# Raw-engine post-norm decoder layer (self-attention, cross-attention, top-2 capacity MoE): two-stream software pipeline with hand-written semaphores, in fp32

A Trainium2 kernel in raw Bass, reviewed for correctness before it was run.

## The reference

~~~python
import numpy as np
import jax
import jax.numpy as jnp
def _softmax(x, axis=-1):
    return jax.nn.softmax(x, axis=axis)
def _gelu(x):
    return jax.nn.gelu(x, approximate=True)
def _silu(x):
    return jax.nn.silu(x)
def _sigmoid(x):
    return jax.nn.sigmoid(x)
def _layernorm(x, axis=-1, eps=1e-05):
    m = jnp.mean(x, axis=axis, keepdims=True)
    v = jnp.var(x, axis=axis, keepdims=True)
    return (x - m) / jnp.sqrt(v + eps)
def _scatter_add(tgt, idx, src, axis=0):
    return tgt.at[idx].add(src)
def _segment_sum(src, seg, n):
    return jax.ops.segment_sum(src, seg, n)
kernel_name = 'mk_decoder_postln_d1_seqx_r8_b4d205'
def setup_inputs(seed: int=0):
    np.random.seed(seed)
    _w = jnp.asarray
    def _rec_inputs():
        import jax
        import jax.numpy as jnp
        _rk = jax.random.key(seed)
        x = -0.0002928 + 1 * jax.random.normal(jax.random.fold_in(_rk, 1), (32, 64, 128), jnp.float32)
        _lenS = 64 - jax.random.randint(jax.random.fold_in(_rk, 7), (32,), 0, max(1, 64 // 4) + 1, jnp.int32)
        _lenS2 = 64 - jax.random.randint(jax.random.fold_in(_rk, 8), (32,), 0, max(1, 64 // 4) + 1, jnp.int32)
        _ctx_1024P = jax.random.normal(jax.random.fold_in(_rk, 11), (32, 16, 128), jnp.float32)
        _ctx_1024c = jax.random.dirichlet(jax.random.fold_in(_rk, 511), 0.3 * jnp.ones((16,), jnp.float32), (32, 64))
        _ctx_1024t = jnp.einsum('bsk,bkd->bsd', _ctx_1024c, _ctx_1024P)
        _ctx_1024t = _ctx_1024t * jax.lax.rsqrt(jnp.mean(jnp.square(_ctx_1024t)) + 1e-12) * 0.953939
        ctx_1024 = -1.39393e-06 + 0.999914 * (_ctx_1024t + 0.3 * jax.random.normal(jax.random.fold_in(_rk, 611), (32, 64, 128), jnp.float32))
        return (x, ctx_1024)
    x, ctx_1024 = _rec_inputs()
    def _L0_attn_setup():
        import jax, jax.numpy as jnp
        import numpy as np
        EPS = 1e-06
        N_HEADS = 16
        def _stable_softmax(x):
            x_max = jax.lax.stop_gradient(jnp.max(x, axis=-1, keepdims=True))
            exp_x = jnp.exp(jnp.clip(x - x_max, -50.0, 50.0))
            return exp_x / (jnp.sum(exp_x, axis=-1, keepdims=True) + EPS)
        key = jax.random.key(seed)
        k1, k2, k3 = jax.random.split(key, 3)
        B, S, D = (2, 256, 128)
        x = jax.random.normal(k1, (B, S, D), dtype=jnp.float32)
        Wqkv = jax.random.normal(k2, (3 * D, D), dtype=jnp.float32) * 0.02
        Wout = jax.random.normal(k3, (D, D), dtype=jnp.float32) * (0.02 / np.sqrt(2))
        return {'x': x, 'Wqkv': Wqkv, 'Wout': Wout}
    _L0_attn_all = _L0_attn_setup()
    _L0_attn_in = {k: v for k, v in _L0_attn_all.items() if k in ('Wqkv', 'Wout')}
    del _L0_attn_all
    def _L0_xattn_setup():
        import jax, jax.numpy as jnp
        import numpy as np
        DIM = 128
        N_HEADS = 16
        HEAD_DIM = DIM // N_HEADS
        B, N, M = (2, 256, 256)
        key = jax.random.key(seed)
        ks = jax.random.split(key, 10)
        s = 1.0 / np.sqrt(DIM)
        return {'x1': jax.random.normal(ks[0], (B, N, DIM), dtype=jnp.float32), 'x2': jax.random.normal(ks[1], (B, M, DIM), dtype=jnp.float32), 'Wq': jax.random.normal(ks[2], (DIM, DIM), dtype=jnp.float32) * s, 'bq': jnp.zeros((DIM,), dtype=jnp.float32), 'Wk': jax.random.normal(ks[3], (DIM, DIM), dtype=jnp.float32) * s, 'bk': jnp.zeros((DIM,), dtype=jnp.float32), 'Wv': jax.random.normal(ks[4], (DIM, DIM), dtype=jnp.float32) * s, 'bv': jnp.zeros((DIM,), dtype=jnp.float32), 'Wo': jax.random.normal(ks[5], (DIM, DIM), dtype=jnp.float32) * s, 'bo': jnp.zeros((DIM,), dtype=jnp.float32)}
    _L0_xattn_all = _L0_xattn_setup()
    _L0_xattn_in = {k: v for k, v in _L0_xattn_all.items() if k in ('Wq', 'bq', 'Wk', 'bk', 'Wv', 'bv', 'Wo', 'bo')}
    del _L0_xattn_all
    def _L0_ffn_setup():
        import jax, jax.numpy as jnp
        import numpy as np
        K = 2
        CAP_FACTOR = 1.25
        key = jax.random.key(seed)
        ks = jax.random.split(key, 6)
        B, T, C, H, E = (8, 256, 128, 512, 8)
        return {'x': jax.random.normal(ks[0], (B, T, C), dtype=jnp.float32), 'Wr': jax.random.normal(ks[1], (C, E), dtype=jnp.float32) * 0.02, 'W1': jax.random.normal(ks[2], (E, C, H), dtype=jnp.float32) * 0.02, 'b1': jax.random.normal(ks[3], (E, H), dtype=jnp.float32) * 0.02, 'W2': jax.random.normal(ks[4], (E, H, C), dtype=jnp.float32) * 0.02, 'b2': jax.random.normal(ks[5], (E, C), dtype=jnp.float32) * 0.02}
    _L0_ffn_all = _L0_ffn_setup()
    _L0_ffn_in = {k: v for k, v in _L0_ffn_all.items() if k in ('Wr', 'W1', 'b1', 'W2', 'b2')}
    del _L0_ffn_all
    return {'x': x, 'ctx_1024': ctx_1024, 'L0_attn_Wqkv': _L0_attn_in['Wqkv'], 'L0_attn_Wout': _L0_attn_in['Wout'], 'L0_xattn_Wq': _L0_xattn_in['Wq'], 'L0_xattn_bq': _L0_xattn_in['bq'], 'L0_xattn_Wk': _L0_xattn_in['Wk'], 'L0_xattn_bk': _L0_xattn_in['bk'], 'L0_xattn_Wv': _L0_xattn_in['Wv'], 'L0_xattn_bv': _L0_xattn_in['bv'], 'L0_xattn_Wo': _L0_xattn_in['Wo'], 'L0_xattn_bo': _L0_xattn_in['bo'], 'L0_ffn_Wr': _L0_ffn_in['Wr'], 'L0_ffn_W1': _L0_ffn_in['W1'], 'L0_ffn_b1': _L0_ffn_in['b1'], 'L0_ffn_W2': _L0_ffn_in['W2'], 'L0_ffn_b2': _L0_ffn_in['b2']}
def reference(x, ctx_1024, L0_attn_Wqkv, L0_attn_Wout, L0_xattn_Wq, L0_xattn_bq, L0_xattn_Wk, L0_xattn_bk, L0_xattn_Wv, L0_xattn_bv, L0_xattn_Wo, L0_xattn_bo, L0_ffn_Wr, L0_ffn_W1, L0_ffn_b1, L0_ffn_W2, L0_ffn_b2):
    import jax
    import jax.numpy as jnp
    def _L0_attn_ref(x, Wqkv, Wout):
        import jax, jax.numpy as jnp
        import numpy as np
        EPS = 1e-06
        N_HEADS = 16
        def _stable_softmax(x):
            x_max = jax.lax.stop_gradient(jnp.max(x, axis=-1, keepdims=True))
            exp_x = jnp.exp(jnp.clip(x - x_max, -50.0, 50.0))
            return exp_x / (jnp.sum(exp_x, axis=-1, keepdims=True) + EPS)
        B, S, D = x.shape
        H = N_HEADS
        Dh = D // H
        scale = 1.0 / np.sqrt(Dh)
        qkv = (x @ Wqkv.T).reshape(B, S, 3, H, Dh)
        qkv = jnp.transpose(qkv, (2, 0, 3, 1, 4))
        q, k, v = (qkv[0], qkv[1], qkv[2])
        scores = jnp.einsum('bhqd,bhkd->bhqk', q, k) * scale
        attn = _stable_softmax(scores)
        out = jnp.einsum('bhqk,bhkd->bhqd', attn, v)
        out = jnp.transpose(out, (0, 2, 1, 3)).reshape(B, S, D)
        return out @ Wout.T
    def _L0_xattn_ref(x1, x2, Wq, bq, Wk, bk, Wv, bv, Wo, bo):
        import jax, jax.numpy as jnp
        import numpy as np
        DIM = 128
        N_HEADS = 16
        HEAD_DIM = DIM // N_HEADS
        B, N, M = (2, 256, 256)
        b, n, _ = x1.shape
        m = x2.shape[1]
        q = x1 @ Wq.T + bq
        k = x2 @ Wk.T + bk
        v = x2 @ Wv.T + bv
        q = q.reshape(b, n, N_HEADS, HEAD_DIM).transpose(0, 2, 1, 3)
        k = k.reshape(b, m, N_HEADS, HEAD_DIM).transpose(0, 2, 1, 3)
        v = v.reshape(b, m, N_HEADS, HEAD_DIM).transpose(0, 2, 1, 3)
        scale = 1.0 / jnp.sqrt(jnp.asarray(HEAD_DIM, dtype=q.dtype))
        scores = jnp.einsum('bhnd,bhmd->bhnm', q, k) * scale
        attn = jax.nn.softmax(scores, axis=-1)
        o = jnp.einsum('bhnm,bhmd->bhnd', attn, v)
        o = o.transpose(0, 2, 1, 3).reshape(b, n, DIM)
        return o @ Wo.T + bo
    def _L0_ffn_ref(x, Wr, W1, b1, W2, b2):
        import jax, jax.numpy as jnp
        import numpy as np
        K = 2
        CAP_FACTOR = 1.25
        B, T, C = x.shape
        E = Wr.shape[1]
        capacity = int(T / E * CAP_FACTOR)
        probs = jax.nn.softmax(x @ Wr, axis=-1)
        topk_probs, topk_experts = jax.lax.top_k(probs, K)
        S = T * K
        e_flat = topk_experts.reshape(B, S)
        p_flat = topk_probs.reshape(B, S)
        x_rep = jnp.repeat(x, K, axis=1)
        onehot = jax.nn.one_hot(e_flat, E, dtype=jnp.int32)
        pos_all = jnp.cumsum(onehot, axis=1) - onehot
        pos = jnp.take_along_axis(pos_all, e_flat[..., None], axis=-1)[..., 0]
        keep = pos < capacity
        pos_c = jnp.minimum(pos, capacity - 1)
        b_idx = jnp.broadcast_to(jnp.arange(B)[:, None], (B, S))
        buf = jnp.zeros((E, B, capacity, C), dtype=x.dtype)
        buf = buf.at[e_flat, b_idx, pos_c].add(x_rep * keep[..., None].astype(x.dtype))
        h = jax.nn.relu(jnp.einsum('ebnc,ech->ebnh', buf, W1) + b1[:, None, None, :])
        y = jnp.einsum('ebnh,ehc->ebnc', h, W2) + b2[:, None, None, :]
        y_tok = y[e_flat, b_idx, pos_c]
        y_tok = y_tok * keep[..., None].astype(x.dtype) * p_flat[..., None]
        out = y_tok.reshape(B, T, K, C).sum(axis=2)
        return out
    x = _layernorm(x + _L0_attn_ref(x, L0_attn_Wqkv, L0_attn_Wout), axis=-1)
    x = _layernorm(x + _L0_xattn_ref(x, ctx_1024, L0_xattn_Wq, L0_xattn_bq, L0_xattn_Wk, L0_xattn_bk, L0_xattn_Wv, L0_xattn_bv, L0_xattn_Wo, L0_xattn_bo), axis=-1)
    x = _layernorm(x + _L0_ffn_ref(x, L0_ffn_Wr, L0_ffn_W1, L0_ffn_b1, L0_ffn_W2, L0_ffn_b2), axis=-1)
    return x
_drawn_inputs = setup_inputs
def setup_inputs(seed=0):
    import zlib
    import numpy as np
    out = dict(_drawn_inputs(seed))
    spreads = {'L0_xattn_bq': (0.0, 0.335),
     'L0_xattn_bk': (0.0, 0.8),
     'L0_xattn_bv': (0.0, 0.1),
     'L0_xattn_bo': (0.0, 0.1)}
    factors = {'L0_attn_Wqkv': 8.0,
     'L0_attn_Wout': 8.0,
     'L0_ffn_Wr': 5.007,
     'L0_ffn_W1': 5.738,
     'L0_ffn_b1': 8.0,
     'L0_ffn_W2': 4.682,
     'L0_ffn_b2': 8.0}
    for name, (base, spread) in spreads.items():
        noise = np.random.default_rng([zlib.crc32(name.encode()), seed]).standard_normal(out[name].shape)
        drawn = base * np.exp(spread * noise) if base else spread * noise
        out[name] = jnp.asarray(drawn.astype(out[name].dtype))
    for name, factor in factors.items():
        out[name] = (out[name] * factor).astype(out[name].dtype)
    return out
~~~

## The kernel

A first version; none has passed the check yet.

The kernel runs the whole decoder layer on one core, with batch elements taken in 16 pairs. Self-attention (A) and cross-attention (B) run as two staggered streams, and each trip handles head A of unit i, tail A of i-1, head B of i-2 and tail B of i-3. Masked Q/K layouts and block-diagonal V with a ones column turn the 16 small heads into full-width matmuls. Routing, dispatch, experts and combine then use one-hot slot matrices, with double buffers for weights and pair tiles. Inputs load in an early group (`first_in`) and a late group (`rest_in`).

~~~python
from contextlib import ExitStack
import concourse.bass as bass
from concourse import mybir
import numpy as np
F32 = mybir.dt.float32
ALU = mybir.AluOpType
ACT = mybir.ActivationFunctionType
AX = mybir.AxisListType
P = 128
BATCH, SEQ, D = 32, 64, 128
PAIRS = BATCH // 2
HEADS, DH = 16, 8
SCALE = 1.0 / float(np.sqrt(DH))
SOFTMAX_EPS = 1e-6
CLIP_FLOOR = float(np.exp(-50.0))
LN_EPS = 1e-5
E = 8
FF = 512
FJ = FF // P
TOPK = 2
CAP = int(SEQ / E * 1.25)
PSLOT = 2 * CAP
ESLOT = PAIRS * PSLOT
DSLOT = E * PSLOT
BSLOT = E * CAP
A, B = 0, 1
def need(eng, sem, count):
    if isinstance(count, int) and count <= 0:
        return
    eng.wait_ge(sem, count)
def capped(n):
    return min(n, PAIRS) if isinstance(n, int) else n
def pipeline(eng, iteration):
    def run(i):
        live = lambda u: not isinstance(u, int) or 0 <= u < PAIRS
        units = (i, i - 2, i - 1, i - 3)
        iteration(*[u if live(u) else None for u in units])
    for i in range(3):
        run(i)
    with eng.Fori(3, PAIRS) as i:
        run(i)
    for i in range(PAIRS, PAIRS + 3):
        run(i)
def decoder_kernel(nc, t_in, out):
    with ExitStack() as ctx:
        def sb(name, shape):
            return ctx.enter_context(nc.sbuf_tensor(name, shape, F32))
        def sem(name):
            return ctx.enter_context(nc.semaphore(name))
        def sem2(name):
            return [sem(name + "_self"), sem(name + "_cross")]
        xT = sb("xT", [P, PAIRS * P])
        cT = sb("cT", [P, PAIRS * P])
        xnat = sb("xnat", [P, PAIRS, D])
        x1b_all = sb("x1b_all", [P, PAIRS, D])
        x2_all = sb("x2_all", [P, PAIRS, D])
        logits = sb("logits", [P, PAIRS, E])
        ident = sb("ident", [P, P])
        hmask = sb("hmask", [P, 4, SEQ])
        before = sb("before", [P, P])
        rank = sb("rank", [P, E])
        slotno = sb("slotno", [P, PSLOT])
        wq = [sb("wq_self", [P, D]), sb("wq_cross", [P, D])]
        wk = [sb("wk_self", [P, D]), sb("wk_cross", [P, D])]
        wv = [sb("wv_self", [P, D]), sb("wv_cross", [P, D])]
        wo = [sb("wo_self", [P, 2, D]), sb("wo_cross", [P, 2, D])]
        wo_full = sb("wo_full", [P, D])
        bias = sb("bias", [P, 4])
        bo_row = sb("bo_row", [1, D])
        ones_row = sb("ones_row", [1, P])
        bv_cols = sb("bv_cols", [P, P])
        bo_all = sb("bo_all", [P, D])
        wr = sb("wr", [P, E])
        b1 = sb("b1", [P, E, FJ])
        b2 = sb("b2", [P, E])
        mhalf = sb("mhalf", [P, 1])
        xs = [sb(f"xs{n}", [P, 2, 2, SEQ]) for n in (A, B)]
        x1T = sb("x1T", [P, 2, SEQ])
        QZ = [sb(f"QZ{n}", [P, 2, 4, SEQ]) for n in (A, B)]
        KM = [sb(f"KM{n}", [P, 2, 4, SEQ]) for n in (A, B)]
        VB = [sb(f"VB{n}", [P, 2, 2, 2, 2, 18]) for n in (A, B)]
        MX = [sb(f"MX{n}", [P, 2, 8]) for n in (A, B)]
        PZ = [sb(f"PZ{n}", [P, 2, 8, SEQ]) for n in (A, B)]
        PT = [sb(f"PT{n}", [P, 2, 4, P]) for n in (A, B)]
        DEN = [sb(f"DEN{n}", [P, 8, 2]) for n in (A, B)]
        REC = [sb(f"REC{n}", [P, 8, 2]) for n in (A, B)]
        ON = [sb(f"ON{n}", [P, 8, 2, 8]) for n in (A, B)]
        OT = [sb(f"OT{n}", [P, 2, SEQ]) for n in (A, B)]
        R = [sb(f"R{n}", [P, D]) for n in (A, B)]
        ST = [sb(f"ST{n}", [P, 6]) for n in (A, B)]
        MV = [sb(f"MV{n}", [P, 2]) for n in (A, B)]
        VE = [sb(f"VE{n}", [P, 1]) for n in (A, B)]
        RS = [sb(f"RS{n}", [P, 1]) for n in (A, B)]
        XN = [sb(f"XN{n}", [P, D]) for n in (A, B)]
        x2T = sb("x2T", [P, P])
        rmax = sb("rmax", [P, PAIRS])
        rz = sb("rz", [P, PAIRS, E])
        prob = sb("prob", [P, PAIRS, E])
        pick = [sb(f"pick{k}", [P, PAIRS, E]) for k in range(TOPK)]
        cand = sb("cand", [P, PAIRS, E])
        chosen = sb("chosen", [P, PAIRS, E])
        gate = sb("gate", [P, PAIRS, E])
        place = sb("place", [P, PAIRS, E])
        disp = sb("disp", [P, PAIRS, E, PSLOT])
        gdisp = sb("gdisp", [P, PAIRS, E, PSLOT])
        x2s = [sb(f"x2s{n}", [P, D]) for n in range(2)]
        buf = sb("buf", [P, E, ESLOT])
        yexp = sb("yexp", [P, E, ESLOT])
        w1 = [sb(f"w1_{n}", [P, FF]) for n in range(2)]
        w2 = [sb(f"w2_{n}", [P, FJ, D]) for n in range(2)]
        HT = [sb(f"HT{n}", [P, FJ, ESLOT]) for n in range(2)]
        yg_in = [sb(f"yg_in{n}", [P, 4, BSLOT]) for n in range(2)]
        yg = [sb(f"yg{n}", [P, 4, P]) for n in range(2)]
        res = [sb(f"res{n}", [P, D]) for n in range(2)]
        bank = [ctx.enter_context(nc.psum_tensor(f"bank{n}", [P, 512], F32)) for n in range(8)]
        S_bank = [bank[0], bank[1]]
        PT_bank = [bank[2], bank[3]]
        QV_bank = bank[4]
        K_bank = bank[5]
        O_bank = bank[6]
        Y_bank = bank[7]
        first_in, rest_in, out_done = sem("first_in"), sem("rest_in"), sem("out_done")
        w_in = [sem("w_in0"), sem("w_in1")]
        zero_ready, ones_ready, bv_ready = sem("zero_ready"), sem("ones_ready"), sem("bv_ready")
        bo_sum, bo_ready = sem("bo_sum"), sem("bo_ready")
        xs_ready = sem2("xs_ready")
        qv_done, k_done = sem2("qv_done"), sem2("k_done")
        qz_ready, vb_ready, km_ready = sem2("qz_ready"), sem2("vb_ready"), sem2("km_ready")
        s_done, mx_ready, z_ready, p_ready = sem2("s_done"), sem2("mx_ready"), sem2("z_ready"), sem2("p_ready")
        t_done, pt_ready, pv_done = sem2("t_done"), sem2("pt_ready"), sem2("pv_done")
        den_ready, rec_ready, on_ready = sem2("den_ready"), sem2("rec_ready"), sem2("on_ready")
        ot_done, ot_ready, y_done = sem2("ot_done"), sem2("ot_ready"), sem2("y_done")
        r_ready, st_ready, mv_ready, ve_ready = sem2("r_ready"), sem2("st_ready"), sem2("mv_ready"), sem2("ve_ready")
        rs_ready, xn_ready, xt_done, xt_ready = sem2("rs_ready"), sem2("xn_ready"), sem2("xt_done"), sem2("xt_ready")
        x1b_ready, x2_kept, lg_done, lg_ready = sem("x1b_ready"), sem("x2_kept"), sem("lg_done"), sem("lg_ready")
        ye_done = [sem("ye_done0"), sem("ye_done1")]
        h_done, h_ready_act, h_ready_dve = sem("h_done"), sem("h_ready_act"), sem("h_ready_dve")
        y_ready = [sem("yexp_ready0"), sem("yexp_ready1")]
        x2s_ready = [sem("x2s_ready0"), sem("x2s_ready1")]
        d_done = [sem("d_done0"), sem("d_done1")]
        buf_ready = [sem("buf_ready0"), sem("buf_ready1")]
        ygin_ready = [sem("ygin_ready0"), sem("ygin_ready1")]
        ygt_done = [sem("ygt_done0"), sem("ygt_done1")]
        yg_ready = [sem("yg_ready0"), sem("yg_ready1")]
        c_done = [sem("c_done0"), sem("c_done1")]
        fr_ready, fst, fmv = [sem("fr0"), sem("fr1")], [sem("fst0"), sem("fst1")], [sem("fmv0"), sem("fmv1")]
        fve, frs, res_ready = [sem("fve0"), sem("fve1")], [sem("frs0"), sem("frs1")], [sem("res0"), sem("res1")]
        router, rz_ready, rexp_ready = sem("router"), sem("rz_ready"), sem("rexp_ready")
        chosen_ready, pos_done, disp_ready, gdisp_ready = sem("chosen_ready"), sem("pos_done"), sem("disp_ready"), sem("gdisp_ready")
        def headed(ap, n):
            return ap.unsqueeze(1).broadcast_to([ap.shape[0], n, *ap.shape[1:]])
        xt_view = [t[:, :].rearrange("p (u b k) -> p u b k", b=2, k=SEQ) for t in (xT, cT)]
        O_view = O_bank[:, 0:288].rearrange("p (n g h d) -> p n g h d", n=8, g=2, h=2)
        block = ctx.enter_context(nc.Block())
        @block.sync
        def _(sp):
            def load(dst, name, s, view=None):
                src = t_in[name] if view is None else view
                sp.dma_start(dst, src).then_inc(s, 16)
                return 1
            half = PAIRS * P // 8
            n = load(xT[:, 0:half], "xT", first_in, t_in["xT"][:, 0:half])
            n += load(wq[A][:], "wq_self", first_in) + load(wk[A][:], "wk_self", first_in)
            n += load(wv[A][:], "wv_self", first_in) + load(hmask[:], "hmask", first_in)
            n += load(ident[:], "ident", first_in)
            assert n == FIRST
            n = load(wo[A][:], "wo_self", rest_in) + load(xnat[:], "xnat", rest_in)
            n += load(xT[:, half:], "xT", rest_in, t_in["xT"][:, half:])
            n += load(cT[:], "cT", rest_in)
            for dst, name in ((wq[B], "wq_cross"), (wk[B], "wk_cross"), (wv[B], "wv_cross"), (wo[B], "wo_cross"),
                              (wo_full, "wo_full"), (bias, "bias"), (bo_row, "bo_row"), (wr, "wr"), (b1, "b1"),
                              (b2, "b2"), (before, "before"), (rank, "rank"), (slotno, "slotno")):
                n += load(dst[:], name, rest_in)
            assert n == REST
            def weights(e, k):
                sp.dma_start(w1[k][:], t_in["w1"][bass.ds(e, 1)].rearrange("o c f -> c (o f)")).then_inc(w_in[k], 16)
                sp.dma_start(w2[k][:], t_in["w2"][bass.ds(e, 1)].rearrange("o (j p) c -> p (o j) c", p=P)).then_inc(w_in[k], 16)
            weights(0, 0)
            weights(1, 1)
            with sp.Fori(1, E // 2) as m:
                for k in range(2):
                    sp.wait_ge(ye_done[k], m)
                    weights(2 * m + k, k)
            with sp.Fori(0, PAIRS // 2) as m:
                for k in range(2):
                    sp.wait_ge(res_ready[k], m + 1)
                    sp.dma_start(out[bass.ds(2 * m + k, 1)].rearrange("o t c -> t (o c)"), res[k][:]).then_inc(out_done, 16)
            sp.wait_ge(out_done, 16 * PAIRS)
        @block.gpsimd
        def _(pool):
            for n in (A, B):
                nc.gpsimd.memset(QZ[n][:], 0.0)
                nc.gpsimd.memset(VB[n][:], 0.0)
            nc.gpsimd.memset(mhalf[:], -0.5)
            nc.gpsimd.memset(ones_row[:], 1.0).then_inc(zero_ready, 1)
            pool.wait_ge(zero_ready, 1)
            for hl in range(2):
                for n in (A, B):
                    ones = VB[n][:].rearrange("p b g l h (e j) -> p (b g l h) e j", e=2)
                    last = nc.gpsimd.memset(ones[64 * hl:64 * hl + 64, :, hl, DH:DH + 1], 1.0)
                last.then_inc(ones_ready, 1)
                pool.wait_ge(ones_ready, hl + 1)
            pool.wait_ge(rest_in, 16 * REST)
            nc.gpsimd.tensor_copy(bv_cols[:], bias[:, 2:3].broadcast_to([P, P])).then_inc(bv_ready, 1)
            def stage(n, u):
                need(pool, k_done[n], u)
                src = xt_view[n][:, bass.ds(u, 1)].rearrange("p o b k -> p (o b) k")
                nc.gpsimd.tensor_copy(xs[n][:], src.unsqueeze(2).broadcast_to([P, 2, 2, SEQ])).then_inc(xs_ready[n], 1)
            def power(n, u):
                need(pool, ve_ready[n], u + 1)
                nc.gpsimd.tensor_tensor(RS[n][:], VE[n][:], mhalf[:], ALU.pow).then_inc(rs_ready[n], 1)
            def iteration(ha, hb, ta, tb):
                if ha is not None:
                    stage(A, ha)
                if hb is not None:
                    stage(B, hb)
                if ta is not None:
                    power(A, ta)
                    need(pool, bo_ready, 1) if isinstance(ta, int) else None
                    need(pool, xn_ready[A], ta + 1)
                    nc.gpsimd.tensor_tensor(x1b_all[:, bass.ds(ta, 1)].rearrange("p o c -> p (o c)"), XN[A][:],
                                            bo_all[:], ALU.add).then_inc(x1b_ready, 1)
                if tb is not None:
                    power(B, tb)
                    need(pool, xn_ready[B], tb + 1)
                    nc.gpsimd.tensor_copy(x2_all[:, bass.ds(tb, 1)].rearrange("p o c -> p (o c)"), XN[B][:])\
                        .then_inc(x2_kept, 1)
            pipeline(pool, iteration)
            pool.wait_ge(x2_kept, PAIRS)
            def copy_x2(p, k):
                nc.gpsimd.tensor_copy(x2s[k][:], x2_all[:, bass.ds(p, 1)].rearrange("p o c -> p (o c)"))\
                    .then_inc(x2s_ready[k], 1)
            for k in range(2):
                copy_x2(k, k)
            with pool.Fori(1, PAIRS // 2) as m:
                for k in range(2):
                    pool.wait_ge(d_done[k], m)
                    copy_x2(2 * m + k, k)
            pool.wait_ge(gdisp_ready, 1)
            for k in range(2):
                pool.wait_ge(y_ready[k], E // 2)
            yv = yexp[:].rearrange("p e (u b s) -> p u b e s", b=2, s=CAP)
            gv = gdisp[:].rearrange("p u e (b s) -> p u b e s", b=2)
            def copy_yg(p, k):
                d = yg_in[k][:].rearrange("p n (e s) -> p n e s", s=CAP)
                for b in range(2):
                    nc.gpsimd.tensor_copy(d[:, b], yv[:, bass.ds(p, 1), b].rearrange("p o e s -> p (o e) s"))
                    last = nc.gpsimd.tensor_copy(d[:, 2 + b], gv[:, bass.ds(p, 1), b].rearrange("p o e s -> p (o e) s"))
                last.then_inc(ygin_ready[k], 1)
            def final_power(k, m):
                pool.wait_ge(fve[k], m + 1)
                nc.gpsimd.tensor_tensor(RS[k][:], VE[k][:], mhalf[:], ALU.pow).then_inc(frs[k], 1)
            for k in range(2):
                copy_yg(k, k)
            with pool.Fori(1, PAIRS // 2) as m:
                for k in range(2):
                    pool.wait_ge(ygt_done[k], m)
                    copy_yg(2 * m + k, k)
                    final_power(k, m - 1)
            for k in range(2):
                final_power(k, PAIRS // 2 - 1)
        @block.scalar
        def _(act):
            def spread_queries(n, u):
                need(act, qv_done[n], u + 1)
                need(act, s_done[n], 2 * u)
                for g in range(4):
                    r = slice(32 * g, 32 * g + 32)
                    src = QV_bank[r, 0:P].rearrange("p (b q) -> p b q", b=2)
                    if n == A:
                        last = nc.scalar.activation(QZ[n][r, :, g], src, ACT.Copy)
                    else:
                        last = nc.scalar.activation(QZ[n][r, :, g], src, ACT.Identity, bias=bias[r, 0:1])
                last.then_inc(qz_ready[n], 1)
            def spread_values(n, u):
                need(act, pv_done[n], 2 * u)
                src = QV_bank[:, P:3 * P].rearrange("p (m h d) -> p m h d", h=2, d=DH)
                dst = VB[n][:].rearrange("p b g l h (e j) -> p (b g l h) e j", e=2)
                for hl in range(2):
                    r = slice(64 * hl, 64 * hl + 64)
                    last = nc.scalar.activation(dst[r, :, hl, 0:DH], src[r, :, hl], ACT.Copy)
                last.then_inc(vb_ready[n], 1)
            def exponentials(n, u, b):
                need(act, z_ready[n], 2 * u + b + 1)
                nc.scalar.activation(PZ[n][:, b], PZ[n][:, b], ACT.Exp, scale=SCALE).then_inc(p_ready[n], 1)
            def turned_probs(n, u, b):
                need(act, t_done[n], 2 * u + b + 1)
                need(act, pv_done[n], 2 * u + b - 1)
                nc.scalar.activation(PT[n][:, b].rearrange("p m q -> p (m q)"), PT_bank[n][:], ACT.Copy)\
                    .then_inc(pt_ready[n], 1)
            def turned_heads(n, u):
                need(act, ot_done[n], u + 1)
                need(act, y_done[n], u)
                nc.scalar.activation(OT[n][:].rearrange("p g q -> p (g q)"), K_bank[:, P:2 * P], ACT.Copy)\
                    .then_inc(ot_ready[n], 1)
            def turned_x(n, u):
                need(act, xt_done[n], u + 1)
                if n == A:
                    need(act, qv_done[B], u)
                    nc.scalar.activation(x1T[:].rearrange("p b q -> p (b q)"), Y_bank[:, P:2 * P], ACT.Copy)\
                        .then_inc(xt_ready[n], 1)
                else:
                    need(act, lg_done, u)
                    nc.scalar.activation(x2T[:], Y_bank[:, P:2 * P], ACT.Copy).then_inc(xt_ready[n], 1)
            def keep_logits(u):
                need(act, lg_done, u + 1)
                nc.scalar.activation(logits[:, bass.ds(u, 1)].rearrange("p o e -> p (o e)"), Y_bank[:, 2 * P:2 * P + E],
                                     ACT.Copy).then_inc(lg_ready, 1)
            act.wait_ge(first_in, 16 * FIRST)
            act.wait_ge(zero_ready, 1)
            act.wait_ge(ones_ready, 2)
            def iteration(ha, hb, ta, tb):
                if ha is not None:
                    spread_queries(A, ha)
                    spread_values(A, ha)
                if hb is not None:
                    if isinstance(hb, int) and hb == 0:
                        act.wait_ge(rest_in, 16 * REST)
                    spread_queries(B, hb)
                    spread_values(B, hb)
                if ta is not None:
                    turned_heads(A, ta)
                if tb is not None:
                    turned_heads(B, tb)
                for b in range(2):
                    if ha is not None:
                        exponentials(A, ha, b)
                    if hb is not None:
                        exponentials(B, hb, b)
                        turned_probs(B, hb, b)
                if ta is not None:
                    turned_x(A, ta)
                if tb is not None:
                    turned_x(B, tb)
                    keep_logits(tb)
            pipeline(act, iteration)
            act.wait_ge(rz_ready, 1)
            nc.scalar.activation(prob[:], rz[:], ACT.Exp).then_inc(rexp_ready, 1)
            bufv = buf[:].rearrange("p e (u s) -> p u e s", s=PSLOT)
            with act.Fori(0, PAIRS // 2) as m:
                act.wait_ge(d_done[0], m + 1)
                nc.scalar.activation(bufv[:, bass.ds(2 * m, 1)].rearrange("p o e s -> p (o e) s"),
                                     bank[0][:, 0:DSLOT].rearrange("p (e s) -> p e s", s=PSLOT), ACT.Copy).then_inc(buf_ready[0], 1)
            def hidden(e, k, j, m):
                act.wait_ge(h_done, FJ * e + j + 1)
                if not isinstance(m, int) or m > 0:
                    act.wait_ge(ye_done[k], m)
                nc.scalar.activation(HT[k][:, j], bank[j][:, 0:ESLOT], ACT.Relu,
                                     bias=b1[:, bass.ds(e, 1), j]).then_inc(h_ready_act, 1)
            def experts(m):
                for k in range(2):
                    e = 2 * m + k
                    for j in (0, 2):
                        hidden(e, k, j, m)
                    if k == 0:
                        continue
                    act.wait_ge(ye_done[0], m + 1)
                    nc.scalar.activation(yexp[:, bass.ds(2 * m, 1)].rearrange("p o s -> p (o s)"), bank[4][:, 0:ESLOT],
                                         ACT.Identity, bias=b2[:, bass.ds(2 * m, 1)]).then_inc(y_ready[0], 1)
            experts(0)
            with act.Fori(1, E // 2) as m:
                experts(m)
            with act.Fori(0, PAIRS // 2) as m:
                for k in range(2):
                    act.wait_ge(ygt_done[k], m + 1)
                    act.wait_ge(c_done[k], m)
                    nc.scalar.activation(yg[k][0:BSLOT].rearrange("p n c -> p (n c)"), bank[k][0:BSLOT, :], ACT.Copy)\
                        .then_inc(yg_ready[k], 1)
        @block.tensor
        def _(pe):
            mm = nc.tensor.matmul
            def project(n, u):
                need(pe, xs_ready[n], u + 1)
                if n == A:
                    need(pe, vb_ready[A], u)
                    need(pe, vb_ready[B], u - 2)
                    q_src = xs[A][:, :, 0]
                else:
                    need(pe, vb_ready[A], capped(u + 3))
                    need(pe, vb_ready[B], u)
                    need(pe, xt_ready[A], u + 1)
                    q_src = x1T[:]
                mm(QV_bank[:, 0:P], wq[n][:], q_src, start=True, stop=True)
                for b in range(2):
                    last = mm(QV_bank[:, P * (b + 1):P * (b + 2)], xs[n][:, b], wv[n][:], start=True, stop=True)
                last.then_inc(qv_done[n], 1)
                if n == A:
                    need(pe, km_ready[A], u)
                    need(pe, km_ready[B], u - 2)
                    need(pe, ot_ready[A], u - 1)
                    need(pe, ot_ready[B], u - 3)
                else:
                    need(pe, km_ready[A], capped(u + 3))
                    need(pe, km_ready[B], u)
                    need(pe, ot_ready[A], u + 1)
                    need(pe, ot_ready[B], u - 1)
                mm(K_bank[:, 0:P], wk[n][:], xs[n][:, :, 0], start=True, stop=True).then_inc(k_done[n], 1)
            def scores(n, u, b):
                need(pe, qz_ready[n], u + 1)
                need(pe, km_ready[n], u + 1)
                need(pe, z_ready[n], 2 * u + b)
                for gp in range(2):
                    last = mm(S_bank[n][:, 256 * gp:256 * gp + 256], QZ[n][:, b, 2 * gp:2 * gp + 2], KM[n][:, b],
                              start=True, stop=True)
                last.then_inc(s_done[n], 1)
            def turn_probs(n, u, b):
                need(pe, p_ready[n], 2 * u + b + 1)
                need(pe, pt_ready[n], 2 * u + b)
                for m in range(4):
                    last = nc.tensor.transpose(PT_bank[n][:, P * m:P * m + P], PZ[n][:, b, 2 * m:2 * m + 2].rearrange("p h k -> p (h k)"), ident[:])
                last.then_inc(t_done[n], 1)
            def weigh_values(n, u, b):
                need(pe, pt_ready[n], 2 * u + b + 1)
                need(pe, vb_ready[n], u + 1)
                if n == A:
                    need(pe, on_ready[A], u)
                    need(pe, on_ready[B], u - 2)
                else:
                    need(pe, on_ready[A], capped(u + 3))
                    need(pe, on_ready[B], u)
                for gp in range(2):
                    for hp in range(2):
                        c = 36 * (4 * b + 2 * gp + hp)
                        last = mm(O_bank[:, c:c + 36], PT[n][:, b, 2 * gp + hp], VB[n][:, b, gp, :, hp],
                                  start=True, stop=True)
                last.then_inc(pv_done[n], 1)
            def turn_heads(n, u):
                need(pe, on_ready[n], u + 1)
                if n == A:
                    need(pe, km_ready[A], capped(u + 2))
                    need(pe, km_ready[B], u)
                    need(pe, ot_ready[A], u)
                    need(pe, ot_ready[B], u - 2)
                else:
                    need(pe, km_ready[A], capped(u + 4))
                    need(pe, km_ready[B], capped(u + 2))
                    need(pe, ot_ready[A], capped(u + 3))
                    need(pe, ot_ready[B], u)
                nc.tensor.transpose(K_bank[:, P:2 * P], ON[n][:].rearrange("p m h d -> p (m h d)"), ident[:])\
                    .then_inc(ot_done[n], 1)
            def project_out(n, u):
                pe.wait_ge(rest_in, 16 * REST)
                need(pe, ot_ready[n], u + 1)
                if n == A:
                    need(pe, lg_ready, u - 2)
                    need(pe, xt_ready[A], u)
                else:
                    need(pe, r_ready[A], capped(u + 3))
                    need(pe, xt_ready[A], capped(u + 2))
                    need(pe, lg_ready, u)
                for b in range(2):
                    r = slice(64 * b, 64 * b + 64)
                    for g in range(2):
                        last = mm(Y_bank[r, 0:D], OT[n][r, g], wo[n][r, g], start=(g == 0), stop=(g == 1))
                last.then_inc(y_done[n], 1)
            def turn_x(n, u):
                need(pe, xn_ready[n], u + 1)
                if n == A:
                    need(pe, r_ready[B], u - 1)
                    need(pe, lg_ready, u - 2)
                else:
                    need(pe, xt_ready[A], capped(u + 3))
                nc.tensor.transpose(Y_bank[:, P:2 * P], XN[n][:], ident[:]).then_inc(xt_done[n], 1)
            def route(u):
                need(pe, xt_ready[B], u + 1)
                mm(Y_bank[:, 2 * P:2 * P + E], x2T[:], wr[:], start=True, stop=True).then_inc(lg_done, 1)
            pe.wait_ge(first_in, 16 * FIRST)
            def iteration(ha, hb, ta, tb):
                if ha is not None:
                    project(A, ha)
                if hb is not None:
                    project(B, hb)
                if ha is not None:
                    scores(A, ha, 0)
                if ta is not None:
                    if isinstance(ta, int) and ta == 0:
                        pe.wait_ge(rest_in, 16 * REST)
                    turn_heads(A, ta)
                if hb is not None:
                    scores(B, hb, 0)
                if tb is not None:
                    turn_heads(B, tb)
                if ha is not None:
                    scores(A, ha, 1)
                if ta is not None:
                    project_out(A, ta)
                if ha is not None:
                    turn_probs(A, ha, 0)
                if hb is not None:
                    scores(B, hb, 1)
                if tb is not None:
                    project_out(B, tb)
                if hb is not None:
                    turn_probs(B, hb, 0)
                if ha is not None:
                    weigh_values(A, ha, 0)
                    turn_probs(A, ha, 1)
                if ta is not None:
                    turn_x(A, ta)
                if hb is not None:
                    turn_probs(B, hb, 1)
                if ha is not None:
                    weigh_values(A, ha, 1)
                if tb is not None:
                    turn_x(B, tb)
                if hb is not None:
                    weigh_values(B, hb, 0)
                if tb is not None:
                    route(tb)
                if hb is not None:
                    weigh_values(B, hb, 1)
            def bias_out():
                pe.wait_ge(rest_in, 16 * REST)
                pe.wait_ge(bv_ready, 1)
                pe.wait_ge(zero_ready, 1)
                mm(Y_bank[:, 3 * P:4 * P], bv_cols[:], wo_full[:], start=True, stop=False)
                mm(Y_bank[:, 3 * P:4 * P], ones_row[:], bo_row[:], start=False, stop=True).then_inc(bo_sum, 1)
            pe.wait_ge(zero_ready, 1)
            bias_out()
            pe.wait_ge(bo_ready, 1)
            pipeline(pe, iteration)
            pe.wait_ge(chosen_ready, 1)
            mm(bank[6][:, 0:PAIRS * E], before[:], chosen[:].rearrange("p u e -> p (u e)"), start=True, stop=True)\
                .then_inc(pos_done, 1)
            pe.wait_ge(disp_ready, 1)
            with pe.Fori(0, PAIRS // 2) as m:
                for k in range(2):
                    pe.wait_ge(x2s_ready[k], m + 1)
                    pe.wait_ge(buf_ready[k], m)
                    mm(bank[k][:, 0:DSLOT], x2s[k][:], disp[:, bass.ds(2 * m + k, 1)].rearrange("p o e s -> p (o e s)"),
                       start=True, stop=True).then_inc(d_done[k], 1)
            for k in range(2):
                pe.wait_ge(buf_ready[k], PAIRS // 2)
            def up(e, k, m):
                pe.wait_ge(w_in[k], 32 * m + 32)
                for j in range(FJ):
                    if not (isinstance(e, int) and e == 0):
                        pe.wait_ge(h_ready_act if j % 2 == 0 else h_ready_dve, 2 * e + (j // 2 + 1) - 2)
                    mm(bank[j][:, 0:ESLOT], w1[k][:, P * j:P * j + P], buf[:, bass.ds(e, 1)].rearrange("p o s -> p (o s)"),
                       start=True, stop=True).then_inc(h_done, 1)
            def down(e, k, m):
                pe.wait_ge(h_ready_act, 2 * e + 2)
                pe.wait_ge(h_ready_dve, 2 * e + 2)
                if not (isinstance(m, int) and m == 0):
                    pe.wait_ge(y_ready[k], m)
                for j in range(FJ):
                    last = mm(bank[4 + k][:, 0:ESLOT], w2[k][:, j], HT[k][:, j], start=(j == 0), stop=(j == FJ - 1))
                last.then_inc(ye_done[k], 1)
            up(0, 0, 0)
            up(1, 1, 0)
            down(0, 0, 0)
            with pe.Fori(1, E // 2) as m:
                up(2 * m, 0, m)
                down(2 * m - 1, 1, m - 1)
                up(2 * m + 1, 1, m)
                down(2 * m, 0, m)
            down(E - 1, 1, E // 2 - 1)
            def turn_pair(k, m):
                pe.wait_ge(ygin_ready[k], m + 1)
                if not (isinstance(m, int) and m == 0):
                    pe.wait_ge(yg_ready[k], m)
                for n in range(4):
                    last = nc.tensor.transpose(bank[k][0:BSLOT, P * n:P * n + P], yg_in[k][:, n], ident[:])
                last.then_inc(ygt_done[k], 1)
            def combine(k, m):
                pe.wait_ge(yg_ready[k], m + 1)
                pe.wait_ge(fr_ready[k], m)
                for b in range(2):
                    last = mm(bank[6 + k][:, 0:D], yg[k][0:BSLOT, 2 + b], yg[k][0:BSLOT, b], start=(b == 0), stop=(b == 1))
                last.then_inc(c_done[k], 1)
            for k in range(2):
                turn_pair(k, 0)
            with pe.Fori(1, PAIRS // 2) as m:
                for k in range(2):
                    combine(k, m - 1)
                    turn_pair(k, m)
            for k in range(2):
                combine(k, PAIRS // 2 - 1)
        @block.vector
        def _(dve):
            V = nc.vector
            def mask_keys(n, u):
                need(dve, k_done[n], u + 1)
                need(dve, s_done[n], 2 * u)
                src = K_bank[:, 0:P].rearrange("p (b k) -> p b k", b=2)
                if n == A:
                    V.tensor_tensor(KM[n][:], src.unsqueeze(2).broadcast_to([P, 2, 4, SEQ]), headed(hmask[:], 2), ALU.mult)\
                        .then_inc(km_ready[n], 1)
                else:
                    for b in range(2):
                        last = V.scalar_tensor_tensor(KM[n][:, b], headed(src[:, b], 4), bias[:, 1:2], hmask[:],
                                                      ALU.add, ALU.mult)
                    last.then_inc(km_ready[n], 1)
            def row_max(n, u, b):
                need(dve, s_done[n], 2 * u + b + 1)
                V.tensor_reduce(MX[n][:, b], S_bank[n][:].rearrange("p (h k) -> p h k", k=SEQ), AX.X, ALU.max)\
                    .then_inc(mx_ready[n], 1)
            def less_max(n, u, b):
                need(dve, mx_ready[n], 2 * u + b + 1)
                need(dve, t_done[n], 2 * u + b - 1)
                V.tensor_tensor(PZ[n][:, b], S_bank[n][:].rearrange("p (h k) -> p h k", k=SEQ),
                                MX[n][:, b].unsqueeze(2).broadcast_to([P, 8, SEQ]), ALU.subtract).then_inc(z_ready[n], 1)
            def turned_probs(n, u, b):
                need(dve, t_done[n], 2 * u + b + 1)
                need(dve, pv_done[n], 2 * u + b - 1)
                V.tensor_scalar(PT[n][:, b].rearrange("p m q -> p (m q)"), PT_bank[n][:], CLIP_FLOOR, None, ALU.max)\
                    .then_inc(pt_ready[n], 1)
            def normalise(n, u):
                need(dve, pv_done[n], 2 * u + 2)
                need(dve, ot_done[n], u)
                for g in range(2):
                    r = slice(64 * g, 64 * g + 64)
                    den = O_view[r, :, g, :, DH]
                    last = V.tensor_scalar(DEN[n][r], den, SOFTMAX_EPS if n == A else 0.0, None, ALU.add)
                last.then_inc(den_ready[n], 1)
                need(dve, den_ready[n], u + 1)
                V.reciprocal(REC[n][:], DEN[n][:]).then_inc(rec_ready[n], 1)
                need(dve, rec_ready[n], u + 1)
                for g in range(2):
                    r = slice(64 * g, 64 * g + 64)
                    last = V.tensor_tensor(ON[n][r], O_view[r, :, g, :, 0:DH],
                                           REC[n][r].unsqueeze(3).broadcast_to([64, 8, 2, DH]), ALU.mult)
                last.then_inc(on_ready[n], 1)
            def residual(n, u):
                need(dve, y_done[n], u + 1)
                if n == A:
                    x = xnat[:, bass.ds(u, 1)]
                else:
                    need(dve, x1b_ready, u + 1)
                    x = x1b_all[:, bass.ds(u, 1)]
                V.tensor_tensor(R[n][:], Y_bank[:, 0:D], x.rearrange("p o c -> p (o c)"), ALU.add).then_inc(r_ready[n], 1)
                need(dve, r_ready[n], u + 1)
                V.bn_stats(ST[n][:], R[n][:]).then_inc(st_ready[n], 1)
                dve.wait_ge(rest_in, 16 * REST)
                need(dve, st_ready[n], u + 1)
                V.bn_aggr(MV[n][:], ST[n][:]).then_inc(mv_ready[n], 1)
                need(dve, mv_ready[n], u + 1)
                V.tensor_scalar(VE[n][:], MV[n][:, 1:2], LN_EPS, None, ALU.add).then_inc(ve_ready[n], 1)
            def layer_norm(n, u):
                need(dve, rs_ready[n], u + 1)
                need(dve, xt_done[n], u)
                need(dve, x1b_ready if n == A else x2_kept, u)
                V.tensor_scalar(XN[n][:], R[n][:], MV[n][:, 0:1], RS[n][:], ALU.subtract, ALU.mult)\
                    .then_inc(xn_ready[n], 1)
            dve.wait_ge(first_in, 16 * FIRST)
            dve.wait_ge(bo_sum, 1)
            V.tensor_copy(bo_all[:], Y_bank[:, 3 * P:4 * P]).then_inc(bo_ready, 1)
            def iteration(ha, hb, ta, tb):
                if ha is not None:
                    mask_keys(A, ha)
                if hb is not None:
                    mask_keys(B, hb)
                if ha is not None:
                    row_max(A, ha, 0)
                    less_max(A, ha, 0)
                if hb is not None:
                    row_max(B, hb, 0)
                    less_max(B, hb, 0)
                if ha is not None:
                    row_max(A, ha, 1)
                    less_max(A, ha, 1)
                if ta is not None:
                    residual(A, ta)
                if ha is not None:
                    turned_probs(A, ha, 0)
                if hb is not None:
                    row_max(B, hb, 1)
                    less_max(B, hb, 1)
                if ta is not None:
                    layer_norm(A, ta)
                if tb is not None:
                    residual(B, tb)
                if ha is not None:
                    turned_probs(A, ha, 1)
                if tb is not None:
                    layer_norm(B, tb)
                if ha is not None:
                    normalise(A, ha)
                if hb is not None:
                    normalise(B, hb)
            pipeline(dve, iteration)
            count = [0]
            def then(ins):
                count[0] += 1
                ins.then_inc(router, 1)
                dve.wait_ge(router, count[0])
            wide = lambda t: t[:].unsqueeze(2).broadcast_to([P, PAIRS, E])
            dve.wait_ge(lg_ready, PAIRS)
            then(V.tensor_reduce(rmax[:], logits[:], AX.X, ALU.max))
            V.tensor_tensor(rz[:], logits[:], wide(rmax), ALU.subtract).then_inc(rz_ready, 1)
            dve.wait_ge(rexp_ready, 1)
            then(V.tensor_reduce(rmax[:], prob[:], AX.X, ALU.add))
            then(V.reciprocal(rmax[:], rmax[:]))
            then(V.tensor_tensor(prob[:], prob[:], wide(rmax), ALU.mult))
            left = prob
            for k in range(TOPK):
                then(V.tensor_reduce(rmax[:], left[:], AX.X, ALU.max))
                then(V.tensor_tensor(cand[:], left[:], wide(rmax), ALU.is_equal))
                then(V.tensor_tensor(cand[:], cand[:], headed(rank[:], PAIRS), ALU.mult))
                then(V.tensor_reduce(rmax[:], cand[:], AX.X, ALU.max))
                then(V.tensor_tensor(pick[k][:], cand[:], wide(rmax), ALU.is_equal))
                if k == 0:
                    flat = lambda t: t[:].rearrange("p u e -> p (u e)")
                    then(V.scalar_tensor_tensor(flat(rz), flat(pick[0]), -2.0, flat(prob), ALU.mult, ALU.add))
                    left = rz
            V.tensor_tensor(chosen[:], pick[0][:], pick[1][:], ALU.add).then_inc(chosen_ready, 1)
            dve.wait_ge(chosen_ready, 1)
            V.tensor_tensor(gate[:], prob[:], chosen[:], ALU.mult)
            dve.wait_ge(pos_done, 1)
            then(V.scalar_tensor_tensor(flat(place), bank[6][:, 0:PAIRS * E], 1.0, flat(chosen), ALU.add, ALU.mult))
            then(V.tensor_scalar(place[:], place[:], -1.0, None, ALU.add))
            V.tensor_tensor(disp[:].rearrange("p u e s -> p (u e) s"), headed(slotno[:], PAIRS * E),
                            flat(place).unsqueeze(2).broadcast_to([P, PAIRS * E, PSLOT]), ALU.is_equal).then_inc(disp_ready, 1)
            dve.wait_ge(disp_ready, 1)
            bufv = buf[:].rearrange("p e (u s) -> p u e s", s=PSLOT)
            with dve.Fori(0, PAIRS // 2) as m:
                dve.wait_ge(d_done[1], m + 1)
                V.tensor_copy(bufv[:, bass.ds(2 * m + 1, 1)].rearrange("p o e s -> p (o e) s"),
                              bank[1][:, 0:DSLOT].rearrange("p (e s) -> p e s", s=PSLOT)).then_inc(buf_ready[1], 1)
            V.tensor_tensor(gdisp[:].rearrange("p u e s -> p (u e) s"), disp[:].rearrange("p u e s -> p (u e) s"),
                            flat(gate).unsqueeze(2).broadcast_to([P, PAIRS * E, PSLOT]), ALU.mult).then_inc(gdisp_ready, 1)
            def experts(m):
                for k in range(2):
                    e = 2 * m + k
                    for j in (1, 3):
                        dve.wait_ge(h_done, FJ * e + j + 1)
                        if not isinstance(m, int) or m > 0:
                            dve.wait_ge(ye_done[k], m)
                        V.tensor_scalar(HT[k][:, j], bank[j][:, 0:ESLOT], b1[:, bass.ds(e, 1), j], 0.0, ALU.add, ALU.max)\
                            .then_inc(h_ready_dve, 1)
                    if k == 0 and (not isinstance(m, int) or m > 0):
                        odd_result(m - 1)
            def odd_result(m):
                dve.wait_ge(ye_done[1], m + 1)
                V.tensor_scalar(yexp[:, bass.ds(2 * m + 1, 1)].rearrange("p o s -> p (o s)"), bank[5][:, 0:ESLOT],
                                b2[:, bass.ds(2 * m + 1, 1)], None, ALU.add).then_inc(y_ready[1], 1)
            experts(0)
            with dve.Fori(1, E // 2) as m:
                experts(m)
            odd_result(E // 2 - 1)
            def sum_stats(k, m):
                dve.wait_ge(c_done[k], m + 1)
                dve.wait_ge(res_ready[k], m)
                V.tensor_tensor(R[k][:], bank[6 + k][:, 0:D], x2_all[:, bass.ds(2 * m + k, 1)].rearrange("p o c -> p (o c)"),
                                ALU.add).then_inc(fr_ready[k], 1)
                dve.wait_ge(fr_ready[k], m + 1)
                V.bn_stats(ST[k][:], R[k][:]).then_inc(fst[k], 1)
                dve.wait_ge(rest_in, 16 * REST)
                dve.wait_ge(fst[k], m + 1)
                V.bn_aggr(MV[k][:], ST[k][:]).then_inc(fmv[k], 1)
                dve.wait_ge(fmv[k], m + 1)
                V.tensor_scalar(VE[k][:], MV[k][:, 1:2], LN_EPS, None, ALU.add).then_inc(fve[k], 1)
            with dve.Fori(0, PAIRS // 2) as m:
                for k in range(2):
                    sum_stats(k, m)
                for k in range(2):
                    dve.wait_ge(frs[k], m + 1)
                    dve.wait_ge(out_done, 32 * m)
                    V.tensor_scalar(res[k][:], R[k][:], MV[k][:, 0:1], RS[k][:], ALU.subtract, ALU.mult)\
                        .then_inc(res_ready[k], 1)
FIRST = 6
REST = 17
def kernel(x, ctx_1024, L0_attn_Wqkv, L0_attn_Wout, L0_xattn_Wq, L0_xattn_bq, L0_xattn_Wk, L0_xattn_bk, L0_xattn_Wv,
           L0_xattn_bv, L0_xattn_Wo, L0_xattn_bo, L0_ffn_Wr, L0_ffn_W1, L0_ffn_b1, L0_ffn_W2, L0_ffn_b2):
    import concourse.bacc as bacc
    from concourse.bass_utils import run_bass_kernel_spmd
    c = np.ascontiguousarray
    def by_group(w):
        t = np.asarray(w).T.reshape(2, 2, 32, D).transpose(0, 2, 1, 3).reshape(64, 2, D)
        return c(np.concatenate([t, t], axis=0))
    x, ctx_1024 = np.asarray(x), np.asarray(ctx_1024)
    wqkv = np.asarray(L0_attn_Wqkv).T
    row = np.arange(P)
    tok, batch = row % SEQ, row // SEQ
    hh = (row // DH) % 4
    f = np.float32
    slot = np.where(batch[:, None, None] == np.arange(2)[None, :, None], np.arange(CAP)[None, None, :], -2)
    arrays = {
        "xT": c(x.reshape(PAIRS * P, D).T),
        "cT": c(ctx_1024.reshape(PAIRS * P, D).T),
        "xnat": c(x.reshape(PAIRS, P, D).transpose(1, 0, 2)),
        "wq_self": c(wqkv[:, 0:D]), "wk_self": c(wqkv[:, D:2 * D]), "wv_self": c(wqkv[:, 2 * D:3 * D]),
        "wo_self": by_group(L0_attn_Wout),
        "wq_cross": c(np.asarray(L0_xattn_Wq).T), "wk_cross": c(np.asarray(L0_xattn_Wk).T),
        "wv_cross": c(np.asarray(L0_xattn_Wv).T), "wo_cross": by_group(L0_xattn_Wo),
        "wo_full": c(np.asarray(L0_xattn_Wo).T),
        "bias": c(np.stack([np.asarray(b) for b in (L0_xattn_bq, L0_xattn_bk, L0_xattn_bv, L0_xattn_bo)], axis=1)),
        "bo_row": c(np.asarray(L0_xattn_bo)[None, :]),
        "wr": c(np.asarray(L0_ffn_Wr)),
        "w1": c(np.asarray(L0_ffn_W1)), "w2": c(np.asarray(L0_ffn_W2)),
        "b1": c(np.asarray(L0_ffn_b1).reshape(E, FJ, P).transpose(2, 0, 1)),
        "b2": c(np.asarray(L0_ffn_b2).T),
        "ident": np.eye(P, dtype=f),
        "hmask": c(np.broadcast_to((hh[:, None, None] == np.arange(4)[None, :, None]), (P, 4, SEQ)).astype(f)),
        "before": ((tok[:, None] < tok[None, :]) & (batch[:, None] == batch[None, :])).astype(f),
        "rank": c(np.broadcast_to(E - np.arange(E), (P, E)).astype(f)),
        "slotno": c(slot.reshape(P, PSLOT).astype(f)),
    }
    nc = bacc.Bacc("TRN2", target_bir_lowering=False, num_devices=1)
    t_in = {k: nc.dram_tensor(f"in_{k}", v.shape, F32, kind="ExternalInput").ap() for k, v in arrays.items()}
    out = nc.dram_tensor("out", (PAIRS, P, D), F32, kind="ExternalOutput").ap()
    decoder_kernel(nc, t_in, out)
    r = run_bass_kernel_spmd(nc, [{f"in_{k}": v for k, v in arrays.items()}], core_ids=[0])
    return r.results[0]["out"].reshape(BATCH, SEQ, D)
~~~

## The check

The check is the build for the chip, then a run in the instruction-level simulator with its race detector on. The run must end, and the outputs must be finite and agree with the reference within bounds. The ways it can end:

A. it passes
B. a data race: two accesses to the same memory (SBUF, PSUM or DRAM) that nothing orders, a PSUM bank conflict among them
C. a semaphore race: a wait that different increments can meet, or an increment or clear that is not ordered with a wait and can change what the wait sees
D. deadlock or hang: instructions wait on each other for ever, whether the build finds the cycle, the simulator stops, or the run times out
E. NaN or inf turns up in an output or on the way
F. wrong values: finite, but they differ from the reference by more than the check allows
G. a read of memory that was never written or still holds another tile's data, or an access out of bounds
H. the build refuses the kernel: no space, an operand or instruction that the hardware rules do not allow, or a check of the builder such as low-precision accumulation
I. the chip stops the program with an error

## The review, before the run

**Input loads, the riskiest area.** `xT` arrives in two DMAs. Columns 0:256 are counted on `first_in` (`half = PAIRS * P // 8`), the rest on `rest_in`. PE, ACT and DVE each wait `first_in, 16 * FIRST`.

GpSimd never does. Its only input wait is `pool.wait_ge(rest_in, 16 * REST)`, and `REST` covers 17 other DMAs. Its first pipeline work is `stage(A, 0)`, where `need(pool, k_done[n], u)` has count 0 and returns without emitting a wait. It then copies `xt_view[A]` unit 0, which is `xT[:, 0:128]`, inside the early DMA's destination.

From u = 1 on, `k_done[A]` carries PE's `first_in` wait over. For u = 0 no edge exists: `zero_ready` and `ones_ready` are GpSimd's own, and `rest_in` comes only from the other DMAs. Both groups are issued from SP, but the Trainium skill's "DMA: Bandwidth & Descriptors" says a later DMA's completion does not show that an earlier one has landed, even on one queue. Values would probably be right in simulated time, but the write and the read are unordered.

**Pipeline banks**, traced at trip i:
- Bank 4: project B waits `vb_ready[A]` ≥ i+1, and the next A waits `vb_ready[B]`. Safe.
- Bank 5: `turn_heads` waits both `km_ready` counts and both `ot_ready` counts. `capped` keeps the drain trips at 16. Safe.
- Bank 6: `weigh_values(B)` waits `on_ready[A]` ≥ i+1, and A waits `on_ready[B]` ≥ i-2. Safe.
- Bank 7: `project_out(B)` waits `r_ready[A]`, `turn_x(A)` waits `r_ready[B]` ≥ i-2, and `turn_x(B)` waits `xt_ready[A]`. The next trip waits `lg_ready`. DVE, ACT and PE never overlap.
- Banks 0–3: `z_ready` and `pt_ready` guard reuse.

**SBUF reuse.** PZ waits `t_done` ≥ 2u+b-1, PT waits `pv_done`, and QZ/KM wait `s_done` ≥ 2u. XN waits `xt_done` and `x1b_ready`/`x2_kept`; x1T waits `qv_done[B]`. R, MV, RS and REC are ordered transitively through PE.

**Deadlock.** Walking the four engine orders through a steady trip and trips 0–2 and 16–18 finds each wait met by earlier program order. No loop count goes negative at i = 3.

**Later phases.**
- `h_done` counts 4e+j+1 in PE order. `up` waits 2e-1 or 2e on the matching reader.
- `w_in[k]` reaches 32m+32 before the next pair of weight DMAs can issue. HT is guarded by `ye_done`, banks 4 and 5 by `y_ready`.
- Combine: `ygt_done`, `yg_ready`, `c_done` and `fr_ready` close every reuse. `final_power` is safe because `sum_stats` waits `res_ready[k]` ≥ m first.
- `out_done` ≥ 32m is the full total of the earlier stores, so no partial DMA count is trusted.

**Space and shapes.** SBUF comes to about 155 KiB per partition. There are eight 2 KiB banks and 108 semaphores. The load counts are 6 and 17, as asserted. Matmul operands with two free dims and `ALU.pow` on GpSimd rest on the builder accepting them.

**Initialisation.** QZ and VB are zeroed before ACT writes; the ones columns follow a wait on the memsets.

**Numerics.** Head order, `by_group`, the ones-column denominator, EPS only for A, folded `bv`/`bo`, tie-breaking through `rank`, the strict `before` prefix and the 10-slot capacity all match the reference. All arithmetic is fp32, so a routing flip is unlikely.

The place that deserves least trust is GpSimd's `stage(A, 0)`, which reads the early `xT` slice behind a wait on the wrong load group. The main way this passes is a detector that treats DMAs of one queue as completing in order.

A 0.20, B 0.61, C 0.04, D 0.03, E 0.01, F 0.03, G 0.03, H 0.04, I 0.01

Forecast: B.

## The result

The version passed the check.

## Why

Only one run of this version is shown, with no earlier try and no run with a part left out. What follows is argued from the code and the skill pages.

**GpSimd's first read of `xT`.** `stage(A, 0)` reads `xT[:, 0:128]`, and `need(pool, k_done[n], u)` emits no wait at u = 0. The only input wait before it is `pool.wait_ge(rest_in, 16 * REST)`, a group that does not name the early `xT` DMA.

There is still a chain. SP issues the six early loads first and the 17 late loads after them. The Trainium skill's "DMA: Bandwidth & Descriptors" makes the semaphore increment a strongly ordered write, which lands after every earlier write from that SDMA engine. Both parts of `xT` have 128 as the slowest dimension on both sides, which by that page's rule gives k = 16.

So each of the 16 engines writes its share of `xT[:, 0:half]` before it posts its increment for `xT[:, half:]`. The wait for 272 cannot pass without all 16 of those increments. The run does not show whether the race detector follows this rule, assumes queue order, or accepts the pair for another reason.

A slip would be to issue the early slice after the late group or from another engine. Counting only late DMAs that use few engines would also break it. The chain would then be gone, and GpSimd could copy unwritten bytes.

**Shared PSUM banks.** At trip i, `turn_heads(A, i-1)` waits for `km_ready[B]` ≥ i-1, which is one past head B's unit i-2. DVE has therefore left bank 5 before PE writes its other columns and ACT reads them.

In bank 7, `need(pe, r_ready[B], u - 1)` gives i-2, one past tail B's unit i-3. DVE's residual read ends before the transpose. An offset smaller by one would let DVE and PE meet in the bank.

**Drain trips.** `capped` limits counts to 16. Without it, `project(B, 14)` at i = 16 would wait for `vb_ready[A]` ≥ 17, which never comes.

**DMA counts.** `w_in[k]` gains 32 per weight pair, and the next pair waits on `ye_done[k]`, so 32m+32 needs both loads in full. `dve.wait_ge(out_done, 32 * m)` asks for all stores of the earlier trips. No wait rests on a partial total.

**`gate`.** Its multiply carries no increment. Later DVE operations, each waited on through `router` and then `disp_ready`, stand between it and the `gdisp` multiply that reads it. DVE is strict FIFO.

**Numerics.** Arithmetic is fp32. The floor `CLIP_FLOOR` is applied only to stream A, as the reference clips only there. Slots at or above `CAP` match nothing in `slotno`, which drops over-capacity tokens.

## On a chip

The order for `stage(A, 0)` rests on the skill page's strongly ordered increment and on the late loads really reaching every engine that carried the early slice, which the shapes suggest but no chip run shows. ScalarE's `Exp` is a table fit (the skill's "ScalarE: Activation LUTs" measures up to 165 ULP), so a near tie in the top-2 routing could fall the other way than in the reference.

## The review in hindsight

The review forecast B, and the version passed. The step that went wrong is applying "a later DMA's completion does not show that an earlier one has landed, even on one queue" to this pair. The page does warn that completion is not FIFO per issuing engine, but by its own rule the warning does not cover every pair.

The warning's own example is a later k = 1 DMA after an earlier k = 16 one, where 15 engines say nothing. The review never worked out k for the two groups. The line `n += load(xT[:, half:], "xT", rest_in, t_in["xT"][:, half:])` has 128 as the slowest dimension on both sides. By the page's rule it posts an increment from every engine that carried the early slice, behind that slice's writes. The sentence "For u = 0 no edge exists" therefore does not follow from the page.

The review was right that GpSimd never waits on `first_in`. It also named a way the version could pass, "a detector that treats DMAs of one queue as completing in order", and gave a pass 0.20. Its bank, drain and count checks agree with the result.

## What to carry to other kernels

Where a wait names a later DMA group than the one that loaded the data, work out k for both before calling it a race or calling it safe. By the skill page, the full count of a k = 16 DMA issued later on the same queue follows the earlier writes of all 16 engines, while a later k = 1 DMA's count says nothing about the other 15. A wait for the full count of the loading DMA's own semaphore needs no such argument and is the one to write. In a skewed pipeline, also check the drain trips, where an uncapped count asks for an increment that never comes.
